# A change to a kernel

A Trainium2 kernel in raw Bass for eight cores. Each change is traced through the code before it is run; then its result is given, and at the end why.

## The inputs

From the reference program:

~~~python
kernel_name = 'mk_seq_postln_d1_jaxref_r4_c762b7'
~~~

The reference program's inputs, by name, type and shape, before any split over the cores:

~~~text
L0_attn_x: float32 [2, 2048, 256]
L0_attn_ln1_g: float32 [256]
L0_attn_ln1_b: float32 [256]
L0_attn_Wq: float32 [256, 1024]
L0_attn_Wk: float32 [256, 1024]
L0_attn_Wv: float32 [256, 1024]
L0_attn_Wo: float32 [1024, 256]
L0_attn_ln2_g: float32 [256]
L0_attn_ln2_b: float32 [256]
L0_attn_Wf1: float32 [256, 1024]
L0_attn_Wf2: float32 [1024, 256]
L0_ffn_q_w: float32 [256, 256]
L0_ffn_q_b: float32 [256]
L0_ffn_k_w: float32 [256, 128]
L0_ffn_k_b: float32 [128]
L0_ffn_v_w: float32 [256, 128]
L0_ffn_v_b: float32 [128]
L0_ffn_o_w: float32 [256, 256]
L0_ffn_o_b: float32 [256]
L0_ffn_router_w: float32 [256, 8]
L0_ffn_router_b: float32 [8]
L0_ffn_w1: float32 [8, 256, 512]
L0_ffn_b1: float32 [8, 512]
L0_ffn_w2: float32 [8, 512, 256]
L0_ffn_b2: float32 [8, 256]
~~~

## The kernel

This version passes the check below. Parts that the changes do not touch are left out, as marked.

~~~python
from contextlib import ExitStack
import concourse.bass as bass
from concourse import mybir
F32 = mybir.dt.float32
BF16 = mybir.dt.bfloat16
U32 = mybir.dt.uint32
F32R = mybir.dt.float32r
ACT = mybir.ActivationFunctionType
ALU = mybir.AluOpType
AX = mybir.AxisListType
P = 128
B, T, D = 2, 2048, 256
ST = 512
NT = ST // P
STEPS = T // ST
CORES = B * STEPS
DC = D // P
H = 16
DH = 64
PAIRS = H // 2
DF = 1024
FC = DF // P
LAT = D // 2
KPH = LAT // H
VW = KPH + 1
PARTS = 2
E = 8
EF = 2 * D
EC = EF // P
EPS_LN = 1e-5
EPS_DEN = 1e-6
def identity_matrix(eng, tile, done):
    eng.memset(tile, 0.0).then_inc(done, 1)
    eng.wait_ge(done, 1)
    eng.affine_select(out=tile, in_=tile, compare_op=ALU.not_equal, fill=1.0, base=0,
                      pattern=[[-1, P]], channel_multiplier=1).then_inc(done, 1)
class Steps:
    def __init__(self, sem):
        self.sem, self.n = sem, 0
    def mark(self, instruction):
        self.n += 1
        instruction.then_inc(self.sem, 1)
def linear_attention_stage(nc, a, scratch, x3_own):
    ctx = ExitStack()
    with ctx:
        def sb(name, shape, dt=F32):
            return ctx.enter_context(nc.sbuf_tensor(name, shape, dt))
        def bank(name):
            return ctx.enter_context(nc.psum_tensor(name, [P, 512], F32))
        def sem(name):
            return ctx.enter_context(nc.semaphore(name))
# ... lines 52 to 98 left out
        A = [bank("acc0"), bank("acc1")]
        TR = bank("turn")
        KQ = [bank("kq0"), bank("kq1")]
        Z = A + KQ
        QUERY_BANKS = Z + Z
        def query_bank(g, n):
            return NUM[n] if g == 0 and n < 2 else QUERY_BANKS[n]
        HIDDEN_BANKS = Z
        V2 = KQ[1]
        num_den = ctx.enter_context(nc.psum_tensor("num_den", [P, 1024], F32))
        NUM = [num_den[:, 512 * o:512 * o + 512] for o in range(2)]
        U = bank("upd")
        TURNED = [[TR, TR], [TR, NUM[1]], [TR, TR], NUM]
# ... lines 112 to 143 left out
        U_USES = 3 * NT
        FFN = [bank[:, 0:D] for bank in (NUM[0], NUM[1], U, TR)]
        SMALL = 16 * 8
        K_EARLY = 5
        block = ctx.enter_context(nc.Block())
        def by_chunk(t):
            return t.rearrange("(c p) n -> p c n", p=P)
        def staged(i):
            return kT[:, 4 * i:4 * i + 4, :].rearrange("p (c o) s -> p c (o s)", c=DC)
        xs = a["L0_attn_x"].rearrange("(n p) d -> p n d", p=P)
        @block.sync
        def _(sp):
# ... lines 156 to 165 left out
            def store_values(g):
                sp.wait_ge(v2_taken, g + 1)
                sp.dma_start(scratch["v"][:, g * NT:(g + 1) * NT, :], vst[:, :, :]).then_inc(v_stored, 16)
            sp.wait_ge(ones_made, 1)
            minus_ones = hidden_parts[:, :, :, :].rearrange("p a b s -> p (a b s)").bitcast(F32)
            sp.dma_start(scratch["k"][:, STACKED, :, :], minus_ones).then_inc(ones_stored, 16)
            sp.dma_start(scratch["q"][:, STACKED, :, :], minus_ones[:, 0:ST]).then_inc(ones_stored, 16)
            for g in range(STEPS + 1):
                if g < STEPS - 1:
                    store_values(g)
                sp.wait_ge(parts_ready, g + 1)
                for j in range(STACKED):
                    if g < STEPS:
                        sp.dma_start(scratch["k"][:, j, :, g * ST:(g + 1) * ST], parts[0][:, K_ROWS[j], :].bitcast(F32)).then_inc(parts_stored, 16)
                    else:
                        sp.dma_start(scratch["q"][:, j, :, :], parts[1][:, Q_ROWS[j], :].bitcast(F32)).then_inc(parts_stored, 16)
            store_values(STEPS - 1)
            sp.wait_ge(ones_stored, 16 * 2)
# ... lines 184 to 186 left out
        def _(pool):
# ... lines 188 to 190 left out
            pool.wait_ge(made, 2)
            pool.affine_select(out=ident[:, :], in_=ident[:, :], compare_op=ALU.not_equal, fill=1.0, base=0,
                               pattern=[[-1, P]], channel_multiplier=1).then_inc(made, 1)
            def root(k, g):
                pool.wait_ge(var_ready[k], g + 1)
                pool.tensor_tensor(rstd[:, :], var_eps[:, :], minus_half[:, :], ALU.pow).then_inc(rstd_ready[k], 1)
            def root1(k, tiles, done):
                pool.wait_ge(var_ready[k], done)
                pool.tensor_tensor(rstd1[:, tiles], var_eps1[:, tiles], minus_half[:, tiles], ALU.pow).then_inc(rstd_ready[k], 1)
            def load_x_norm(g):
                pool.wait_ge(norm_ready[0], g * NT)
                if g >= 3:
                    pool.wait_ge(proj_full, g - 2)
                    pool.wait_ge(v2_full, g - 2)
                pool.dma_start(x_norm[:, :, :], xs[:, g * NT:(g + 1) * NT, :]).then_inc(x_norm_ld, 16)
# ... lines 206 to 222 left out
            def load_x(g):
                pool.dma_start(x[:, :, :], xs[:, g * NT:(g + 1) * NT, :]).then_inc(x_ld, 16)
            def add_input(g):
                pool.wait_ge(norm_ready[1], g * NT + NT)
                pool.tensor_tensor(x1[:, :, :], x1[:, :, :], x[:, :, :], ALU.add).then_inc(skip_ready, 1)
                pool.wait_ge(skip_ready, g + 1)
# ... lines 229 to 244 left out
            pool.wait_ge(made, 4)
            pool.affine_select(out=causal[:, :], in_=causal[:, :], compare_op=ALU.is_ge, fill=0.0, base=0,
                               pattern=[[1, P]], channel_multiplier=-1).then_inc(made, 1)
            pool.wait_ge(made, 5)
# ... lines 249 to 252 left out
        W_ALL = 16 * 5
        @block.vector
        def _(v):
# ... lines 256 to 266 left out
            def split_feat(g, c):
                v.wait_ge(norm_taken[0], g * DC + c + 1)
                if g:
                    v.wait_ge(v_full, g * 2 * NT)
                own.mark(v.tensor_copy(feat_parts[:, 0, c, :], feat[:, c, :]))
                v.wait_ge(dve, own.n)
                v.tensor_tensor(feat_parts[:, 1, c, :], feat[:, c, :], feat_parts[:, 0, c, :], ALU.subtract).then_inc(feat_split, 1)
# ... lines 274 to 281 left out
            def normalise(k, g, src, dst):
                v.wait_ge(rstd_ready[k], g + 1)
                for t in range(NT):
                    v.tensor_scalar(dst[:, t, :], src(t), meanvar[:, t, 0:1], rstd[:, t:t + 1],
                                    ALU.subtract, ALU.mult).then_inc(norm_ready[k], 1)
# ... lines 287 to 296 left out
            def residual_statistics(g, tiles):
                statistics1(1, tiles, u_taken, lambda t: g * U_USES + (3 * t + 3 if t < NT - 1 else U_USES))
            def normalise1(k, tiles, done):
                v.wait_ge(rstd_ready[k], done)
                for t in tiles:
                    v.tensor_scalar(x3[:, t, :], y_tile(t), meanvar1[:, t, 0:1], rstd1[:, t:t + 1],
                                    ALU.subtract, ALU.mult).then_inc(norm_ready[k], 1)
            def phi_keys(g, n):
                v.wait_ge(k_exp, g * PAIRS + n + 1)
                v.scalar_tensor_tensor(kT[:, n, :], Z[n % 4][:, :], 0.0, ex[:, n % 2, :], ALU.max, ALU.add).then_inc(k_phi, 1)
            def phi_queries(g, n):
                v.wait_ge(q_exp, g * PAIRS + n + 1)
                v.scalar_tensor_tensor(qT[:, n, :], query_bank(g, n)[:, :], 0.0, ex[:, n % 2, :], ALU.max, ALU.add).then_inc(q_phi, 1)
            def mask(g, ch, q):
                v.wait_ge(kq_full, g * 16 + 4 * ch + q + 1)
                if g >= 2 and ch == 0 and q == 2:
                    v.wait_ge(v_stored, 16 * (g - 1))
                v.tensor_tensor(att[:, 8 * (q // 2) + q % 2:8 * (q // 2) + 8:2, :], KQ[q % 2][:, :].rearrange("p (h s) -> p h s", h=4),
                                causal[:, :].rearrange("p (o s) -> p o s", o=1).broadcast_to([P, 4, P]), ALU.mult).then_inc(masked, 1)
# ... lines 316 to 337 left out
            def residual(g, ch, use):
                v.wait_ge(u_full, g * U_USES + use + 1)
                if ch == 0:
                    v.wait_ge(x_ld, g * 16 + 16)
                v.tensor_tensor(x1[:, ch, :], U[:, 0:D], x[:, ch, :], ALU.add).then_inc(u_taken, 1)
            def next_values(g):
                v.wait_ge(v2_full, g + 1)
                if g:
                    v.wait_ge(v_stored, 16 * g)
                v.tensor_tensor(vst[:, :, :], V2[:, :].rearrange("p (t n) -> p t n", t=NT),
                                vb[:, :].rearrange("p (o n) -> p o n", o=1).broadcast_to([P, NT, LAT]), ALU.add).then_inc(v2_taken, 1)
            def split_first(g):
                v.wait_ge(proj_taken, g + 1)
                if 0 < g < STEPS:
                    v.wait_ge(parts_stored, 16 * STACKED * g)
                place = g // STEPS
                own.mark(v.tensor_copy(parts[place][:, 0, :], proj[:, place, :]))
            def split_others(g):
                place = g // STEPS
                v.wait_ge(dve, own.n)
                v.tensor_tensor(parts[place][:, 1, :], proj[:, place, :], parts[place][:, 0, :],
                                ALU.subtract).then_inc(parts_ready, 1)
            def keep_own(g):
                v.wait_ge(norm_ready[2], g * NT + NT)
                mine = own_step[:, g:g + 1]
                if g == 0:
                    v.tensor_scalar(x3_own[:, :, :], x3[:, :, :], mine, None, ALU.mult).then_inc(own_added, 1)
                else:
                    v.wait_ge(own_added, g)
                    v.scalar_tensor_tensor(x3_own[:, :, :], x3[:, :, :], mine, x3_own[:, :, :],
                                           ALU.mult, ALU.add).then_inc(own_added, 1)
            def split_feat2(g):
                for c in range(DC):
                    v.wait_ge(norm_taken[1], g * DC + c + 1)
                    own.mark(v.tensor_copy(feat2_parts[:, 0, c, :], feat2[:, c, :]))
                    v.wait_ge(dve, own.n)
                    v.tensor_tensor(feat2_parts[:, 1, c, :], feat2[:, c, :], feat2_parts[:, 0, c, :],
                                    ALU.subtract).then_inc(feat2_split, 1)
# ... lines 376 to 386 left out
            def x_tile(t):
                return x_norm[:, t, :]
            def y_tile(t):
                return y[:, t, :]
# ... lines 391 to 505 left out
        def _(s):
            for dst, name in ((ln1g, "L0_attn_ln1_g"), (ln1b, "L0_attn_ln1_b"), (ln2g, "L0_attn_ln2_g"), (ln2b, "L0_attn_ln2_b")):
                s.dma_start(dst[:, :], a[name].rearrange("(c p) -> p c", p=P),
                            allow_slow_non_contiguous=True).then_inc(small_ld, 16)
            s.dma_start(qb[:, :], a["L0_ffn_q_b"].rearrange("(h e d) -> h e d", h=H, e=2)[:, 0, :]
                        .rearrange("h (d o) -> h d o", o=1), allow_slow_non_contiguous=True).then_inc(small_ld, 16)
            s.dma_start(kb[:, :], a["L0_ffn_k_b"].rearrange("(p o) -> p o", o=1), allow_slow_non_contiguous=True).then_inc(small_ld, 16)
            s.dma_start(own_step[:, :], a["own_step"]).then_inc(small_ld, 16)
            s.dma_start(vb[:, :], a["L0_ffn_v_b"].rearrange("(o n) -> o n", o=1).broadcast_to([P, LAT])).then_inc(small_ld, 16)
            s.wait_ge(small_ld, SMALL)
            def take_turned(k, g, c, dst, gain=None, shift=None):
                s.wait_ge(norm_turned[k], g * DC + c + 1)
                if gain is None:
                    s.activation(dst[:, c, :], TURNED[k][c][:, :], ACT.Copy).then_inc(norm_taken[k], 1)
                else:
                    s.activation(dst[:, c, :], TURNED[k][c][:, :], ACT.Identity, bias=shift[:, c:c + 1], scale=gain[:, c:c + 1])\
                     .then_inc(norm_taken[k], 1)
            def exponential(full, done, g, n, use, bank):
                s.wait_ge(full, g * PAIRS + n + 1)
                s.activation(ex[:, n % 2, :], bank[:, :], ACT.Relu, scale=-1.0).then_inc(below_ready, 1)
                s.wait_ge(below_ready, use + 1)
                s.activation(ex[:, n % 2, :], ex[:, n % 2, :], ACT.Exp, scale=-1.0).then_inc(done, 1)
            def keys(g, ns):
                for n in ns:
                    if n >= 2:
                        s.wait_ge(k_phi, g * PAIRS + n - 1)
                    exponential(k_full, k_exp, g, n, g * 2 * PAIRS + n, Z[n % 4])
            def take_projection(g, bias):
                s.wait_ge(proj_full, g + 1)
                if 0 < g < STEPS:
                    s.wait_ge(parts_ready, g)
                s.activation(proj[:, g // STEPS, :], A[g // STEPS][:, :], ACT.Identity, bias=bias[:, :]).then_inc(proj_taken, 1)
            def take_values(g, ch, half):
                s.wait_ge(v_full, g * 8 + 2 * ch + half + 1)
                s.activation(vt[:, 8 * half:8 * half + 8, 0:DH], A[half][:, :].rearrange("p (h d) -> p h d", h=8),
                             ACT.Copy).then_inc(v_taken, 1)
            def take_outputs(g, ch, half):
                s.wait_ge(o_turned, g * 8 + 2 * ch + half + 1)
                s.activation(oT[:, 4 * half:4 * half + 4, :].rearrange("p f s -> p (f s)"), TR[:, :],
                             ACT.Copy).then_inc(o_taken, 1)
# ... lines 546 to 599 left out
        def _(pe):
            def turn(blocks, full, into=TR):
                for i, block_in in enumerate(blocks):
                    last = pe.transpose(into[:, i * P:(i + 1) * P], block_in, ident[:, :])
                last.then_inc(full, 1)
            def turn_norm(k, g, c, src):
                if k < 3:
                    pe.wait_ge(norm_ready[k], g * NT + NT)
                if c and TURNED[k][c] is TURNED[k][c - 1]:
                    pe.wait_ge(norm_taken[k], g * DC + c)
                turn([src[:, t, c * P:(c + 1) * P] for t in range(NT)], norm_turned[k], TURNED[k][c])
            def project(dst, lhs, rhs, full, chunks=DC):
                for c in range(chunks):
                    last = pe.matmul(dst, lhs(c), rhs(c), start=(c == 0), stop=(c == chunks - 1))
                last.then_inc(full, 1)
            def split_project(dst, lhs, rhs, full):
                products = [(c, i, j) for c in range(DC) for i, j in ((0, 0), (0, 1), (1, 0))]
                for k, (c, i, j) in enumerate(products):
                    last = pe.matmul(dst, lhs(i, c), rhs(j, c), start=(k == 0), stop=(k == len(products) - 1))
                last.then_inc(full, 1)
            def pair_projection(w, n, into, full):
                split_project(into[:, :], lambda i, c: w[:, i, c, n * P:(n + 1) * P],
                              lambda j, c: feat_parts[:, j, c, :], full)
            def key_projection(g, n):
# ... lines 624 to 630 left out
            def query_projection(g, n):
                if n == (0 if g else 2):
                    pe.wait_ge(k_phi, g * PAIRS + PAIRS)
                for before in range(n):
                    if query_bank(g, before) is query_bank(g, n):
                        pe.wait_ge(q_phi, g * PAIRS + before + 1)
                pair_projection(wq, n, query_bank(g, n), q_full)
# ... lines 638 to 651 left out
            def values(g, ch, half):
                for c in range(DC):
                    value_products(g, ch, half, c)
# ... lines 655 to 662 left out
            def scores(g, ch, half):
# ... lines 664 to 667 left out
                for i in range(4):
                    pair = 4 * half + i
                    for o in range(2):
                        rows = slice(o * DH, (o + 1) * DH)
                        last = pe.matmul(KQ[o][:, i * P:(i + 1) * P], kT[rows, pair, ch * P:(ch + 1) * P],
                                         qT[rows, pair, ch * P:(ch + 1) * P], start=True, stop=True)
                        if i == 3:
                            last.then_inc(kq_full, 1)
            def free_update_bank(g, use):
                if use or g:
                    pe.wait_ge(u_taken, g * U_USES + use)
            def state_update(g, ch, half, use):
# ... lines 680 to 682 left out
                for i in range(4):
                    for o in range(2):
                        h = 8 * half + 2 * i + o
                        last = pe.matmul(U[o * DH:(o + 1) * DH, i * (DH + 1):(i + 1) * (DH + 1)], kt[:, h, :],
                                         vt[:, h, :], start=True, stop=True)
                last.then_inc(u_full, 1)
            def output_pair(g, ch, half, i):
# ... lines 690 to 699 left out
                pair = 4 * half + i
                into = NUM[i // 2][:, (i % 2) * 2 * (DH + 1):(i % 2 + 1) * 2 * (DH + 1)]
                pe.matmul(into, qT[:, pair, ch * P:(ch + 1) * P], state[:, pair, :, :].rearrange("p o w -> p (o w)"),
                          start=True, stop=False)
                for o in range(2):
                    last = pe.matmul(into[:, o * (DH + 1):(o + 1) * (DH + 1)], att[:, 2 * pair + o, :], vt[:, 2 * pair + o, :],
                                     start=False, stop=(o == 1))
                if i == 3:
                    last.then_inc(nd_full, 1)
            def outputs(g, ch, half):
                for i in range(4):
                    output_pair(g, ch, half, i)
# ... lines 712 to 724 left out
            def attention_out(g, ch, use):
                free_update_bank(g, use)
                if g == 0 and ch == 0:
                    pe.wait_ge(w_ld, W_ALL)
                pe.wait_ge(o_taken, g * 8 + 2 * ch + 2)
                project(U[:, 0:D], lambda c: oT[:, c, :], lambda c: wo[:, c, :], u_full, PAIRS)
            def next_values(g):
                pe.wait_ge(norm_taken[2], g * DC + DC)
                for t in range(NT):
                    for c in range(DC):
                        last = pe.matmul(V2[:, t * LAT:(t + 1) * LAT], feat3[:, c, t * P:(t + 1) * P], vw[:, c, :],
                                         start=(c == 0), stop=(c == DC - 1))
                last.then_inc(v2_full, 1)
            def next_keys(g, taken):
                pe.wait_ge(norm_taken[2], g * DC + DC)
                pe.wait_ge(v_taken, taken)
                project(A[0][:, :], lambda c: kw[:, c, :], lambda c: feat3[:, c, :], proj_full)
            def own_queries():
                pe.wait_ge(norm_taken[3], DC)
                project(A[1][:, :], lambda c: qw[:, c, :], lambda c: feat[:, c, :], proj_full)
# ... lines 745 to 748 left out
                    def turn_another(c):
                        if c == 0:
                            pe.wait_ge(keys_taken, g * 8 + 2 * ch + 2)
                        if ch == NT - 2 and not first:
                            turn_norm(2, g - 1, c, x3)
                        if ch == NT - 1 and not last:
                            turn_norm(0, g + 1, c, xn)
# ... lines 756 to 815 left out
                    split_project(HIDDEN_BANKS[j % 4][:, :], lambda i, c: wf1[:, i, c, j * P:(j + 1) * P],
                                  lambda i, c: feat2_parts[:, i, c, :], hidden_full)
                def hidden_out(j):
                    pe.wait_ge(hidden_split, g * FC + j + 1)
                    if j == 0:
                        pe.wait_ge(o_ready, g * 8 + 8)
                        pe.wait_ge(u_taken, g * U_USES + U_USES)
                        pe.wait_ge(norm_taken[1], g * DC + DC)
                    for t in range(NT):
                        for k, (h, w) in enumerate(((0, 0), (0, 1), (1, 0))):
                            last_mm = pe.matmul(FFN[t], hidden_parts[:, j % 2, h, t * P:(t + 1) * P], wf2[:, w, j, :],
                                                start=(j == 0 and k == 0), stop=(j == FC - 1 and k == 2))
                        if j == FC - 1:
                            last_mm.then_inc(ffn_full, 1)
                    if j < FC - 1:
                        last_mm.then_inc(hidden_used, 1)
                for j in range(4):
                    hidden(j)
                for j in range(4, FC):
                    hidden_out(j - 4)
                    hidden(j)
                for j in range(FC - 4, FC):
                    hidden_out(j)
                    if j >= FC - 3 and j < FC - 1 and not last:
                        query_projection(g + 1, j - FC + 3)
            pe.wait_ge(made, 3)
            for c in range(DC):
                turn_norm(0, 0, c, xn)
            for n in range(PAIRS):
                if n % 4 == 0:
                    pe.wait_ge(in_split[0], n + 4)
                key_projection(0, n)
            pe.wait_ge(in_split[1], 8)
            pe.wait_ge(set_up, 2)
            for g in range(STEPS):
                body(g, g == 0, g == STEPS - 1)
            for c in range(DC):
                turn_norm(2, STEPS - 1, c, x3)
            pe.wait_ge(own_added, STEPS)
            for c in range(DC):
                turn_norm(3, 0, c, x3_own)
            next_keys(STEPS - 1, STEPS * 8)
            own_queries()
            next_values(STEPS - 1)
KEY_TILES = T // P
RG = 32
GROUPS = P // RG
UNITS = 2 * NT
VM = 32
PARTIALS = P // VM
QUADS = KEY_TILES // PARTIALS
SETS = 4
FOUR = 4
PT = 10
SHIFT_BANKS = 3
K_ROWS, Q_ROWS = (0, 1, 0), (0, 0, 1)
STACKED = len(K_ROWS)
RAW_ROWS = STACKED * KPH
LEAD = UNITS + 6
TURNED_AFTER = 2
SUMMED_AFTER = 6
def raw_slot(h, u):
    turns = max(h - 1, 0) + (1 if h and u >= TURNED_AFTER else 0)
    sums = max(h - 3, 0) + (1 if h >= 3 and u >= SUMMED_AFTER else 0)
    return h * UNITS + u + turns + sums
def turn_slot(h):
    return raw_slot(h + 1, TURNED_AFTER) - 1 if h < H - 1 else raw_slot(H - 1, UNITS - 1) + 1
def sum_slot(h):
    return raw_slot(h + 3, SUMMED_AFTER) - 1 if h < H - 3 else turn_slot(H - 1) + 1 + h - (H - 3)
class ExpertConstants:
    def __init__(self, nc, ctx):
        def sb(name, shape, dt=F32):
            return ctx.enter_context(nc.sbuf_tensor(name, shape, dt))
        self.ow, self.rw = sb("ow", [P, D]), sb("rw", [P, DC, E])
        self.ob, self.b1 = sb("ob", [P, DC]), sb("b1", [P, E, EC])
        self.rb, self.b2 = sb("rb", [P, NT, E]), sb("b2", [E, D])
        self.ident = sb("c_ident", [P, P])
        self.iota_i, self.iota = sb("iota_i", [P, E], mybir.dt.int32), sb("iota", [P, E])
        self.minus_half = sb("c_minus_half", [P, 1])
        self.ao = sb("ao", [LAT, ST])
        self.ld = ctx.enter_context(nc.semaphore("c_ld"))
        self.made = ctx.enter_context(nc.semaphore("c_made"))
        self.LD = 16 * (5 + NT)
def load_expert_constants(sp, a, ec):
    sp.dma_start(ec.ow[:, :], a["L0_ffn_o_w"][0:LAT, :]).then_inc(ec.ld, 16)
    sp.dma_start(ec.rw[:, :, :], a["L0_ffn_router_w"].rearrange("(c p) e -> p c e", p=P)).then_inc(ec.ld, 16)
    sp.dma_start(ec.b2[:, :], a["L0_ffn_b2"]).then_inc(ec.ld, 16)
    sp.dma_start(ec.ob[:, :], a["L0_ffn_o_b"].rearrange("(c p) -> p c", p=P),
                 allow_slow_non_contiguous=True).then_inc(ec.ld, 16)
    sp.dma_start(ec.b1[:, :, :], a["L0_ffn_b1"].rearrange("e (j p) -> p e j", p=P),
                 allow_slow_non_contiguous=True).then_inc(ec.ld, 16)
    for t in range(NT):
        sp.dma_start(ec.rb[:, t, :], a["L0_ffn_router_b"].rearrange("(o n) -> o n", o=1).broadcast_to([P, E])).then_inc(ec.ld, 16)
def make_expert_constants(pool, ec):
    pool.iota(ec.iota_i[:, :], pattern=[[1, E]], base=0, channel_multiplier=0).then_inc(ec.made, 1)
    pool.wait_ge(ec.made, 3)
    pool.tensor_copy(ec.iota[:, :], ec.iota_i[:, :]).then_inc(ec.made, 1)
    pool.memset(ec.minus_half[:, :], -0.5).then_inc(ec.made, 1)
    pool.wait_ge(ec.made, 5)
    pool.wait_ge(ec.ld, ec.LD)
def softmax_attention_stage(nc, a, scratch, w1, w2, ec):
    ctx = ExitStack()
    with ctx:
        def sb(name, shape, dt=F32):
            return ctx.enter_context(nc.sbuf_tensor(name, shape, dt))
        def ps(name, shape, dt=F32):
            return ctx.enter_context(nc.psum_tensor(name, shape, dt))
        def sem(name):
            return ctx.enter_context(nc.semaphore(name))
        qs = sb("qs", [P, SETS, ST], F32R)
        ks = sb("ks", [P, SETS, ST], F32R)
        v_all = sb("v_all", [P, KEY_TILES, H, VW])
        w_in = sb("w_in", [P, 2, FOUR, 512])
        v_in = w_in[:, 1, :, :].rearrange("p i (c n) -> p (i c) n", n=LAT)
        pt = sb("pt", [P, PT, ST])
        tops = sb("tops", [P, 2, 2, NT])
        top = sb("top", [NT, 2, P])
        top_rows = sb("top_rows", [NT, 2, 2, P], F32R)
        av_out = sb("av_out", [P, 2, ST])
        pick = sb("pick", [P, VW])
        sums = sb("sums", [P, H, NT, VW])
        ao_rows = w_in[:, (E - 2) % 2, 0, :].rearrange("p (t h d) -> p t h d", t=NT, h=H)
        shares = sb("shares", [P, H, NT, 1])
        S1 = [ps(f"raw{i}", [P, 1024]) for i in range(2)]
        S2 = [ps(f"shifted{i}", [P, 512]) for i in range(SHIFT_BANKS)]
        AV = ps("av", [P, 512])
        AO_TURNED = S2[0]
        stack_ld = [sem(f"stack_ld{h}") for h in range(H)]
        shift_ld = [sem(f"shift_ld{i}") for i in range(2)]
        w_ld = [sem(f"b_w_ld{i}") for i in range(2)]
        w_split = sem("w_split")
        picked, av_clear = sem("picked"), sem("av_clear")
        v_ld, v_set = sem("v_ld"), sem("v_set")
        slot_full, slot_taken = sem("slot_full"), sem("slot_taken")
        rows_high, rows_ready = sem("rows_high"), sem("rows_ready")
        shifted_full, exp_done = sem("shifted_full"), sem("exp_done")
        av_quad, av_taken = sem("av_quad"), sem("av_taken")
        shares_ready, ao_ready, ao_turned = sem("shares_ready"), sem("ao_ready"), sem("ao_turned")
        block = ctx.enter_context(nc.Block())
        STACK_LD = 16 * 2
        SHIFT_LD = 16 * 2 * GROUPS
        UNIT_SPLITS = 2 * FOUR
        @block.sync
        def _(sp):
            def load_stack(h):
                if h >= SETS:
                    sp.wait_ge(shifted_full, (h - SETS + 1) * KEY_TILES)
                sp.dma_start(qs[:, h % SETS, :].bitcast(F32), scratch["q"][h].rearrange("j d s -> (j d) s")
                             .rearrange("(o r) s -> o r s", o=1).broadcast_to([GROUPS, RG, ST])).then_inc(stack_ld[h], 16)
                sp.dma_start(ks[:, h % SETS, :].bitcast(F32), scratch["k"][h].rearrange("j d (g s) -> g (j d) s", g=GROUPS))\
                  .then_inc(stack_ld[h], 16)
            def load_shift(h):
                sp.wait_ge(rows_ready, h + 1)
                for g in range(GROUPS):
                    for i in range(2):
                        row = g * RG + RAW_ROWS + i
                        sp.dma_start(qs[row:row + 1, h % SETS, :].rearrange("o (t s) -> o t s", s=P).bitcast(F32),
                                     top_rows[:, h % 2, i, :].bitcast(F32)).then_inc(shift_ld[h % 2], 16)
            def load_weights(e):
                if e >= 2:
                    sp.wait_ge(w_split, (e - 1) * UNIT_SPLITS)
                elif e == 1:
                    sp.wait_ge(v_set, 2)
                sp.dma_start(w_in[:, e % 2, 0:2, :], a["L0_ffn_w1"][e].rearrange("(c p) n -> p c n", p=P)).then_inc(w_ld[e % 2], 16)
                sp.dma_start(w_in[:, e % 2, 2:4, :].rearrange("p i (j d) -> p (i j) d", d=D),
                             a["L0_ffn_w2"][e].rearrange("(j p) d -> p j d", p=P)).then_inc(w_ld[e % 2], 16)
            load_stack(0)
            sp.dma_start(v_in, scratch["v"]).then_inc(v_ld, 16)
            for h in range(1, SETS):
                load_stack(h)
            load_weights(0)
            load_expert_constants(sp, a, ec)
            load_weights(1)
            for h in range(H):
                load_shift(h)
                if h + SETS - 1 < H and h:
                    load_stack(h + SETS - 1)
                if h >= 2 and h % 2 == 0 and h // 2 + 1 < E:
                    load_weights(h // 2 + 1)
        @block.gpsimd
        def _(pool):
            pool.memset(v_all[:, :, :, :], 1.0).then_inc(v_set, 1)
            pool.memset(ec.ident[:, :], 0.0).then_inc(ec.made, 1)
            pool.wait_ge(ec.made, 1)
            pool.affine_select(out=ec.ident[:, :], in_=ec.ident[:, :], compare_op=ALU.not_equal, fill=1.0, base=0,
                               pattern=[[-1, P]], channel_multiplier=1).then_inc(ec.made, 1)
            pool.wait_ge(v_set, 1)
            pool.wait_ge(v_ld, 16)
            pool.tensor_copy(v_all[:, :, :, 0:KPH].rearrange("p c h d -> p (c h) d"),
                             v_in.rearrange("p c (h d) -> p (c h) d", d=KPH)).then_inc(v_set, 1)
            pool.memset(pick[:, :], 0.0).then_inc(picked, 1)
            for q in range(PARTIALS):
                pool.wait_ge(picked, q + 1)
                pool.affine_select(out=pick[:, :], in_=pick[:, :], compare_op=ALU.not_equal, fill=1.0, base=-q * VM,
                                   pattern=[[-1, VW]], channel_multiplier=1).then_inc(picked, 1)
            def split_weights(n):
                e, u = divmod(n, FOUR)
                if u == 0:
                    pool.wait_ge(w_ld[e % 2], 32 * (e // 2 + 1))
                w = w1[:, e, u, :, :] if u < 2 else w2[:, e, u - 2, :, :]
                pool.tensor_copy(w[:, 0, :], w_in[:, e % 2, u, :]).then_inc(w_split, 1)
                pool.wait_ge(w_split, n * 2 + 1)
                pool.tensor_tensor(w[:, 1, :], w_in[:, e % 2, u, :], w[:, 0, :], ALU.subtract).then_inc(w_split, 1)
            def split_tops(h):
                pool.wait_ge(slot_taken, turn_slot(h) + 1)
                if h >= 2:
                    pool.wait_ge(shift_ld[h % 2], h // 2 * SHIFT_LD)
                high, low = (top_rows[:, h % 2, i, :] for i in range(2))
                pool.tensor_copy(high, top[:, h % 2, :]).then_inc(rows_high, 1)
                pool.wait_ge(rows_high, h + 1)
                pool.tensor_tensor(low, top[:, h % 2, :], high, ALU.subtract).then_inc(rows_ready, 1)
            done = 0
            for h in range(H):
                split_tops(h)
                upto = min(E * FOUR, (h + 1) * E * FOUR // (H - 1))
                for n in range(done, upto):
                    split_weights(n)
                done = upto
            make_expert_constants(pool, ec)
        @block.vector
        def _(v):
            v.memset(AV[:, :], 0.0).then_inc(av_clear, 1)
            def maxima(h, u):
                tile, half = divmod(u, 2)
                n = raw_slot(h, u)
                v.wait_ge(slot_full, n + 1)
                v.tensor_reduce(tops[:, h % 2, half, tile:tile + 1], S1[n % 2][:, :], axis=AX.X, op=ALU.max).then_inc(slot_taken, 1)
            def take_rows(h):
                n = turn_slot(h)
                if h >= 2:
                    v.wait_ge(rows_ready, h - 1)
                v.wait_ge(slot_full, n + 1)
                v.tensor_reduce(top[:, h % 2, :], S1[n % 2][0:NT, 0:2 * P].rearrange("t (f s) -> t s f", f=2),
                                axis=AX.X, op=ALU.max).then_inc(slot_taken, 1)
            def take_sums(h):
                n = sum_slot(h)
                v.wait_ge(slot_full, n + 1)
                v.tensor_copy(sums[:, h, :, :], S1[n % 2][:, 0:NT * VW].rearrange("p (t w) -> p t w", t=NT)).then_inc(slot_taken, 1)
            def weigh_outputs(heads, count, done):
                v.wait_ge(slot_taken, sum_slot(heads.stop - 1) + 1)
                v.reciprocal(shares[:, heads, :, :], sums[:, heads, :, KPH:VW]).then_inc(shares_ready, 1)
                v.wait_ge(shares_ready, done)
                v.tensor_tensor(ao_rows[:, :, heads, :].rearrange("p t h d -> p h t d"), sums[:, heads, :, 0:KPH],
                                shares[:, heads, :, :].broadcast_to([P, count, NT, KPH]), ALU.mult).then_inc(ao_ready, 1)
            for h in range(H):
                for u in range(UNITS):
                    if h and u == TURNED_AFTER:
                        take_rows(h - 1)
                    if h >= 3 and u == SUMMED_AFTER:
                        take_sums(h - 3)
                    maxima(h, u)
            take_rows(H - 1)
            take_sums(H - 3)
            take_sums(H - 2)
            v.wait_ge(w_split, (E - 1) * UNIT_SPLITS)
            weigh_outputs(slice(0, H - 1), H - 1, 1)
            take_sums(H - 1)
            weigh_outputs(slice(H - 1, H), 1, 2)
            v.wait_ge(ao_turned, 1)
            v.tensor_copy(ec.ao[:, :], AO_TURNED[:, :]).then_inc(av_clear, 1)
            v.wait_ge(av_clear, 2)
        @block.scalar
        def _(s):
            def take_output(h):
                s.wait_ge(av_quad, (h + 1) * QUADS)
                if h >= 2:
                    s.wait_ge(slot_full, sum_slot(h - 2) + 1)
                s.activation(av_out[:, h % 2, :], AV[:, :], ACT.Copy).then_inc(av_taken, 1)
            for r in range(H * KEY_TILES):
                s.wait_ge(shifted_full, r + 1)
                if r >= PT:
                    s.wait_ge(av_quad, (r - PT) // PARTIALS + 1)
                s.activation(pt[:, r % PT, :], S2[r % SHIFT_BANKS][:, :], ACT.Exp, scale=KPH ** -0.5).then_inc(exp_done, 1)
                if r % KEY_TILES == 2 and r >= KEY_TILES:
                    take_output(r // KEY_TILES - 1)
            take_output(H - 1)
        @block.tensor
        def _(pe):
            def free_slot(n):
                if n >= 2:
                    pe.wait_ge(slot_taken, n - 1)
                return S1[n % 2]
            def raw(h, u):
                tile, half = divmod(u, 2)
                if u == 0:
                    pe.wait_ge(stack_ld[h], STACK_LD)
                into = free_slot(raw_slot(h, u))
                for part in range(2):
                    g = 2 * half + part
                    rows = slice(g * RG, g * RG + RAW_ROWS)
                    last = pe.matmul(into[:, part * 512:(part + 1) * 512], qs[rows, h % SETS, tile * P:(tile + 1) * P],
                                     ks[rows, h % SETS, :], start=True, stop=True)
                last.then_inc(slot_full, 1)
            def turn_tops(h):
                pe.wait_ge(slot_taken, raw_slot(h, UNITS - 1) + 1)
                into = free_slot(turn_slot(h))
                if h == 0:
                    pe.wait_ge(ec.made, 2)
                for half in range(2):
                    last = pe.transpose(into[0:NT, half * P:(half + 1) * P], tops[:, h % 2, half, :], ec.ident[:, :])
                last.then_inc(slot_full, 1)
            def sum_parts(h):
                pe.wait_ge(av_taken, h + 1)
                into = free_slot(sum_slot(h))
                if h == 0:
                    pe.wait_ge(picked, PARTIALS + 1)
                for t in range(NT):
                    last = pe.matmul(into[:, t * VW:(t + 1) * VW], av_out[:, h % 2, t * P:(t + 1) * P], pick[:, :],
                                     start=True, stop=True)
                last.then_inc(slot_full, 1)
            def ahead(i):
                h, u = divmod(i, UNITS)
                if h < H:
                    raw(h, u)
                if 1 <= h <= H and u == TURNED_AFTER - 1:
                    turn_tops(h - 1)
                if 3 <= h <= H + 1 and u == SUMMED_AFTER - 1:
                    sum_parts(h - 3)
            def shifted(r):
                if r >= H * KEY_TILES:
                    return
                h, c = divmod(r, KEY_TILES)
                i, g = divmod(c, GROUPS)
                if c == 0:
                    pe.wait_ge(shift_ld[h % 2], (h // 2 + 1) * SHIFT_LD)
                if r >= SHIFT_BANKS:
                    pe.wait_ge(exp_done, r - SHIFT_BANKS + 1)
                rows = slice(g * RG, g * RG + RAW_ROWS + 2)
                pe.matmul(S2[r % SHIFT_BANKS][:, :], ks[rows, h % SETS, i * P:(i + 1) * P], qs[rows, h % SETS, :],
                          start=True, stop=True).then_inc(shifted_full, 1)
            def weigh(k):
                h, quad = divmod(k, QUADS)
                if k == 0:
                    pe.wait_ge(av_clear, 1)
                    pe.wait_ge(v_set, 2)
                if quad == 0 and h:
                    pe.wait_ge(av_taken, h)
                for q in range(PARTIALS):
                    r = k * PARTIALS + q
                    pe.wait_ge(exp_done, r + 1)
                    last = pe.matmul(AV[q * VM:q * VM + VW, :], v_all[:, q * (T // GROUPS // P) + quad, h, :],
                                     pt[:, r % PT, :], start=(quad == 0), stop=(quad == QUADS - 1))
                last.then_inc(av_quad, 1)
            for i in range(LEAD):
                ahead(i)
            shifted(0)
            shifted(1)
            for k in range(H * QUADS):
                at = k * PARTIALS
                shifted(at + 2)
                ahead(LEAD + 2 * k)
                shifted(at + 3)
                if k:
                    weigh(k - 1)
                shifted(at + 4)
                ahead(LEAD + 2 * k + 1)
                shifted(at + 5)
            weigh(H * QUADS - 1)
            sum_parts(H - 1)
            pe.wait_ge(ao_ready, 2)
            for t in range(NT):
                last = pe.transpose(AO_TURNED[:, t * P:(t + 1) * P], ao_rows[:, t, :, :].rearrange("p h d -> p (h d)"), ec.ident[:, :])
            last.then_inc(ao_turned, 1)
def experts_stage(nc, scratch, ec, x3, w1, w2, out):
    ctx = ExitStack()
    with ctx:
        def sb(name, shape, dt=F32):
            return ctx.enter_context(nc.sbuf_tensor(name, shape, dt))
        def bank(name):
            return ctx.enter_context(nc.psum_tensor(name, [P, 512], F32))
        def sem(name):
            return ctx.enter_context(nc.semaphore(name))
        ow, rw, ob, b1, rb, b2 = ec.ow, ec.rw, ec.ob, ec.b1, ec.rb, ec.b2
        ident, iota, minus_half = ec.ident, ec.iota, ec.minus_half
        aoT = ec.ao
        moe, res = sb("moe", [P, NT, D]), sb("res", [P, NT, D])
        mlaT = sb("mlaT", [P, DC, ST])
        mla_parts = sb("mla_parts", [P, 2, DC, ST], F32R)
        logits = sb("logits", [P, NT, E])
        probs = sb("probs", [P, NT, E])
        small = sb("small", [P, NT])
        weight_sum = sb("weight_sum", [P, NT])
        best = sb("best", [P, NT, 8])
        best_at = sb("best_at", [P, NT, 8], U32)
        at_f = sb("at_f", [P, NT, 2])
        weight = sb("weight", [P, NT, 2])
        chosen = sb("chosen", [P, 2, NT, E])
        comb = sb("comb", [P, NT, E])
        combT = sb("combT", [E, ST])
        gelu = sb("gelu", [P, 2, ST])
        h1 = sb("h1", [P, 2, 2, EC, ST], F32R)
        stats = sb("c_stats", [P, NT, 6])
        meanvar = sb("c_meanvar", [P, NT, 2])
        var_eps, rstd = sb("c_var_eps", [P, NT]), sb("c_rstd", [P, NT])
        A = [bank("h1_0"), bank("h1_1")]
        H2 = [bank(f"h2_{t}") for t in range(NT)]
        R, CT = bank("router"), bank("comb_ps")
        out_stored = sem("out_stored")
        acc_full, acc_taken = sem("c_acc_full"), sem("c_acc_taken")
        mla_split = sem("mla_split")
        h1_split = sem("h1_split")
        h2_full, h2_taken = sem("h2_full"), sem("h2_taken")
        logits_full, logits_ready, exp_ready, comb_ready = (sem(n) for n in ("logits_full", "logits_ready", "c_exp", "comb_ready"))
        combT_full, combT_ready = sem("combT_full"), sem("combT_ready")
        var_ready, rstd_ready, res_ready = sem("c_var"), sem("c_rstd_ready"), sem("res_ready")
        dve = sem("c_dve")
        A_USES, H2_USES = DC + E * EC, (E + 1) * NT
        BIAS_AT = 3
        def h2_use(e):
            return NT * (BIAS_AT if e is None else e + (e >= BIAS_AT))
        PRODUCTS = ((0, 0), (0, 1), (1, 0))
        block = ctx.enter_context(nc.Block())
        @block.gpsimd
        def _(pool):
            for t in range(NT):
                pool.wait_ge(var_ready, t + 1)
                pool.tensor_tensor(rstd[:, t:t + 1], var_eps[:, t:t + 1], minus_half[:, :], ALU.pow).then_inc(rstd_ready, 1)
        @block.sync
        def _(sp):
            outs = out.rearrange("(n p) d -> p n d", p=P)
            for t in range(NT):
                sp.wait_ge(res_ready, t + 1)
                sp.dma_start(outs[:, t, :], res[:, t, :]).then_inc(out_stored, 16)
            sp.wait_ge(out_stored, 16 * NT)
        @block.vector
        def _(v):
            own = Steps(dve)
            def step(instruction):
                own.mark(instruction)
                v.wait_ge(dve, own.n)
            def by_expert(column):
                return column.rearrange("p (t o) -> p t o", o=1).broadcast_to([P, NT, E])
            def split(high, low, src, done):
                step(v.tensor_copy(high, src))
                v.tensor_tensor(low, src, high, ALU.subtract).then_inc(done, 1)
            def split_mla():
                for c in range(DC):
                    v.wait_ge(acc_taken, c + 1)
                    split(mla_parts[:, 0, c, :], mla_parts[:, 1, c, :], mlaT[:, c, :], mla_split)
            def split_hidden(e, j):
                v.wait_ge(acc_taken, DC + e * EC + j + 1)
                if e >= 2 and j == 0:
                    v.wait_ge(h2_full, h2_use(e - 2) + NT)
                split(h1[:, e % 2, 0, j, :], h1[:, e % 2, 1, j, :], gelu[:, j % 2, :], h1_split)
            def route():
                v.wait_ge(logits_full, 1)
                step(v.tensor_tensor(logits[:, :, :], R[:, 0:NT * E].rearrange("p (t e) -> p t e", t=NT), rb[:, :, :], ALU.add))
                step(v.tensor_reduce(small[:, :], logits[:, :, :], axis=AX.X, op=ALU.max))
                v.tensor_tensor(logits[:, :, :], logits[:, :, :], by_expert(small[:, :]), ALU.subtract).then_inc(logits_ready, 1)
                v.wait_ge(exp_ready, 1)
                step(v.tensor_reduce(small[:, :], probs[:, :, :], axis=AX.X, op=ALU.add))
                step(v.reciprocal(small[:, :], small[:, :]))
                own.mark(v.tensor_tensor(probs[:, :, :], probs[:, :, :], by_expert(small[:, :]), ALU.mult))
                v.wait_ge(dve, own.n)
                for t in range(NT):
                    own.mark(v.max(best[:, t, :], probs[:, t, :]))
# ... lines 1272 to 1286 left out
            def combine(e):
                if e == 0:
                    v.wait_ge(comb_ready, 1)
                for t in range(NT):
                    combine_tile(e, t)
# ... lines 1292 to 1304 left out
            def weights():
                v.tensor_tensor(comb[:, :, :], chosen[:, 0, :, :], chosen[:, 1, :, :], ALU.add).then_inc(comb_ready, 1)
            def twice_input():
                step(v.tensor_tensor(x3[:, :, :], x3[:, :, :], x3[:, :, :], ALU.add))
            def statistics(t):
                v.wait_ge(h2_taken, H2_USES - NT + t + 1)
                step(v.scalar_tensor_tensor(res[:, t, :], moe[:, t, :], 0.3, x3[:, t, :], ALU.mult, ALU.add))
                step(v.bn_stats(stats[:, t, :], res[:, t, :]))
                step(v.bn_aggr(meanvar[:, t, :], stats[:, t, :]))
                v.tensor_scalar(var_eps[:, t:t + 1], meanvar[:, t, 1:2], EPS_LN, None, ALU.add).then_inc(var_ready, 1)
            def normalise(t):
                v.wait_ge(rstd_ready, t + 1)
                v.tensor_scalar(res[:, t, :], res[:, t, :], meanvar[:, t, 0:1], rstd[:, t:t + 1],
                                ALU.subtract, ALU.mult).then_inc(res_ready, 1)
            split_mla()
            route()
            weights()
            for e in range(E):
                for j in range(EC):
                    split_hidden(e, j)
                if e == BIAS_AT - 1:
                    v.wait_ge(combT_full, 1)
                    v.tensor_copy(combT[:, :], CT[0:E, :]).then_inc(combT_ready, 1)
                if e == BIAS_AT + 1:
                    combine(None)
                if e >= 1:
                    combine(e - 1)
            twice_input()
            for t in range(NT):
                combine_tile(E - 1, t)
                statistics(t)
                if t:
                    normalise(t - 1)
            normalise(NT - 1)
        @block.scalar
        def _(s):
            for c in range(DC):
                s.wait_ge(acc_full, c + 1)
                s.activation(mlaT[:, c, :], A[c][:, :], ACT.Identity, bias=ob[:, c:c + 1]).then_inc(acc_taken, 1)
            s.wait_ge(logits_ready, 1)
            s.activation(probs[:, :, :], logits[:, :, :], ACT.Exp).then_inc(exp_ready, 1)
            for e in range(E):
                for j in range(EC):
                    chunk = e * EC + j
                    s.wait_ge(acc_full, DC + chunk + 1)
                    if chunk >= 2:
                        s.wait_ge(h1_split, chunk - 1)
                    s.activation(gelu[:, j % 2, :], A[j % 2][:, :], ACT.Gelu, bias=b1[:, e, j:j + 1]).then_inc(acc_taken, 1)
        @block.tensor
        def _(pe):
            def front():
                for c in range(DC):
                    pe.matmul(A[c][:, :], ow[:, c * P:(c + 1) * P], aoT[:, :], start=True, stop=True).then_inc(acc_full, 1)
                pe.wait_ge(acc_taken, DC)
                for t in range(NT):
                    for c in range(DC):
                        last = pe.matmul(R[:, t * E:(t + 1) * E], mlaT[:, c, t * P:(t + 1) * P], rw[:, c, :],
                                         start=(c == 0), stop=(c == DC - 1))
                last.then_inc(logits_full, 1)
            def hidden(e):
                for j in range(EC):
                    pe.wait_ge(acc_taken, DC + e * EC + j - 1)
                    for c in range(DC):
                        if e == 0 and j == 0:
                            pe.wait_ge(mla_split, c + 1)
                        for i, (w, m) in enumerate(PRODUCTS):
                            last = pe.matmul(A[j % 2][:, :], w1[:, e, c, w, j * P:(j + 1) * P], mla_parts[:, m, c, :],
                                             start=(c == 0 and i == 0), stop=(c == DC - 1 and i == len(PRODUCTS) - 1))
                    last.then_inc(acc_full, 1)
            def free_h2(use):
                if use >= NT:
                    pe.wait_ge(h2_taken, use - NT + 1)
            def turn_weights():
                pe.wait_ge(comb_ready, 1)
                for t in range(NT):
                    last = pe.transpose(CT[0:E, t * P:(t + 1) * P], comb[:, t, :], ident[:, :])
                last.then_inc(combT_full, 1)
            def second_biases():
                pe.wait_ge(combT_ready, 1)
                for t in range(NT):
                    free_h2(h2_use(None) + t)
                    pe.matmul(H2[t][:, 0:D], combT[:, t * P:(t + 1) * P], b2[:, :], start=True, stop=True).then_inc(h2_full, 1)
            def expert_out(e):
                pe.wait_ge(h1_split, (e + 1) * EC)
                for t in range(NT):
                    free_h2(h2_use(e) + t)
                    for j in range(EC):
                        for i, (h, w) in enumerate(PRODUCTS):
                            last = pe.matmul(H2[t][:, 0:D], h1[:, e % 2, h, j, t * P:(t + 1) * P],
                                             w2[:, e, j // 2, w, (j % 2) * D:(j % 2 + 1) * D],
                                             start=(j == 0 and i == 0), stop=(j == EC - 1 and i == len(PRODUCTS) - 1))
                    last.then_inc(h2_full, 1)
            front()
            hidden(0)
            for e in range(1, E):
                hidden(e)
                expert_out(e - 1)
                if e == BIAS_AT - 1:
                    turn_weights()
                if e == BIAS_AT:
                    second_biases()
            expert_out(E - 1)
def post_ln_block(nc, a, out):
    scratch = {
        "k": nc.dram_tensor("k_parts", [H, STACKED + 1, KPH, T], F32).ap(),
        "v": nc.dram_tensor("v_scratch", [P, T // P, LAT], F32).ap(),
        "q": nc.dram_tensor("q_parts", [H, STACKED + 1, KPH, ST], F32).ap(),
    }
    with nc.sbuf_tensor("x3_own", [P, NT, D], F32) as x3_own:
        linear_attention_stage(nc, a, scratch, x3_own)
        with (
            nc.sbuf_tensor("w1", [P, E, DC, 2, EF], F32R) as w1,
            nc.sbuf_tensor("w2", [P, E, 2, 2, EF], F32R) as w2,
            ExitStack() as small,
        ):
            ec = ExpertConstants(nc, small)
            softmax_attention_stage(nc, a, scratch, w1, w2, ec)
            experts_stage(nc, scratch, ec, x3_own, w1, w2, out)
_WEIGHTS = ["L0_attn_" + n for n in ("ln1_g", "ln1_b", "Wq", "Wk", "Wv", "Wo", "ln2_g", "ln2_b", "Wf1", "Wf2")] + \
           ["L0_ffn_" + n for n in ("q_w", "q_b", "k_w", "k_b", "v_w", "v_b", "o_w", "o_b", "router_w", "router_b",
                                    "w1", "b1", "w2", "b2")]
def kernel(**inputs):
    import numpy as np
    import concourse.bacc as bacc
    from concourse.bass_utils import run_bass_kernel_spmd
    nc = bacc.Bacc("TRN2", target_bir_lowering=False, num_devices=CORES)
    weights = {f"in_{name}": np.ascontiguousarray(inputs[name]) for name in _WEIGHTS}
    aps = {name: nc.dram_tensor(f"in_{name}", weights[f"in_{name}"].shape, F32, kind="ExternalInput").ap()
           for name in _WEIGHTS}
    aps["L0_attn_x"] = nc.dram_tensor("in_x", [T, D], F32, kind="ExternalInput").ap()
    aps["own_step"] = nc.dram_tensor("in_own_step", [P, STEPS], F32, kind="ExternalInput").ap()
    out = nc.dram_tensor("out", [ST, D], F32, kind="ExternalOutput").ap()
    post_ln_block(nc, aps, out)
    x = np.asarray(inputs["L0_attn_x"])
    in_maps = []
    for core in range(CORES):
        batch, step = divmod(core, STEPS)
        own_step = np.zeros((P, STEPS), np.float32)
        own_step[:, step] = 1.0
        in_maps.append({**weights, "in_x": np.ascontiguousarray(x[batch]), "in_own_step": own_step})
    r = run_bass_kernel_spmd(nc, in_maps, core_ids=list(range(CORES)))
    return np.concatenate([r.results[core]["out"] for core in range(CORES)]).reshape(B, T, D)
~~~

## The check

Each version is built for the chip and then run in the instruction-level simulator with its race detector on. The run must end, and the outputs must be finite and agree with the reference within bounds. A version can fail by a data race, a semaphore race, a deadlock, NaN or inf, wrong values, a read of memory that it has not written, or a refusal by the build. The simulator fills memory that was never written with NaN and refuses most reads of bytes that still belong to an earlier tile. The race detector takes semaphore waits and drains, with what follows from them, as order. Queue order serves between TensorE's matmuls and transposes, except in the row-tile case below; on another engine it does not order a compute instruction's write after an earlier compute instruction's read, whatever the distance. It also counts as data races, when nothing orders them, two engines on one PSUM bank and 32-partition quadrant, reads included; two matmuls from different row tiles of one tiling mode into one bank and quadrant; and two Pool instructions in which different Q7 cores both read or both write the same 16 partitions, the cores being counted from each operand's start partition. A wait on an engine's compute instruction covers its earlier compute instructions. Most reads of SBUF or PSUM bytes last written under another tensor's name are refused, padding included.

## Change 1, to the kernel above

~~~diff
--- before.py
+++ after.py
@@ -913,7 +913,7 @@
     pool.memset(ec.minus_half[:, :], -0.5).then_inc(ec.made, 1)
     pool.wait_ge(ec.made, 5)
     pool.wait_ge(ec.ld, ec.LD)
-def softmax_attention_stage(nc, a, scratch, w1, w2, ec):
+def softmax_attention_stage(nc, a, scratch, w1, w2, ec, x3_own):
     ctx = ExitStack()
     with ctx:
         def sb(name, shape, dt=F32):
@@ -980,8 +980,10 @@
                 sp.dma_start(w_in[:, e % 2, 2:4, :].rearrange("p i (j d) -> p (i j) d", d=D),
                              a["L0_ffn_w2"][e].rearrange("(j p) d -> p j d", p=P)).then_inc(w_ld[e % 2], 16)
             load_stack(0)
+            sp.wait_ge(stack_ld[0], STACK_LD)
+            load_stack(1)
             sp.dma_start(v_in, scratch["v"]).then_inc(v_ld, 16)
-            for h in range(1, SETS):
+            for h in range(2, SETS):
                 load_stack(h)
             load_weights(0)
             load_expert_constants(sp, a, ec)
@@ -1156,8 +1158,17 @@
                     last = pe.matmul(AV[q * VM:q * VM + VW, :], v_all[:, q * (T // GROUPS // P) + quad, h, :],
                                      pt[:, r % PT, :], start=(quad == 0), stop=(quad == QUADS - 1))
                 last.then_inc(av_quad, 1)
+            def keep_warm():
+                pe.matmul(S2[0][:, :], x3_own[:, 0, 0:P], x3_own[:, 0:2, :].rearrange("p t d -> p (t d)"), start=True, stop=True)
+            def fill(k):
+                h, u = divmod(LEAD + 2 * k + 1, UNITS)
+                if h < H:
+                    into = free_slot(raw_slot(h, u))
+                    now = k // QUADS
+                    pe.matmul(into[:, 0:512], ks[:, now % SETS, 0:P], qs[:, now % SETS, :], start=True, stop=True)
             for i in range(LEAD):
                 ahead(i)
+                keep_warm()
             shifted(0)
             shifted(1)
             for k in range(H * QUADS):
@@ -1168,6 +1179,7 @@
                 if k:
                     weigh(k - 1)
                 shifted(at + 4)
+                fill(k)
                 ahead(LEAD + 2 * k + 1)
                 shifted(at + 5)
             weigh(H * QUADS - 1)
@@ -1418,7 +1430,7 @@
             ExitStack() as small,
         ):
             ec = ExpertConstants(nc, small)
-            softmax_attention_stage(nc, a, scratch, w1, w2, ec)
+            softmax_attention_stage(nc, a, scratch, w1, w2, ec, x3_own)
             experts_stage(nc, scratch, ec, x3_own, w1, w2, out)
 _WEIGHTS = ["L0_attn_" + n for n in ("ln1_g", "ln1_b", "Wq", "Wk", "Wv", "Wo", "ln2_g", "ln2_b", "Wf1", "Wf2")] + \
            ["L0_ffn_" + n for n in ("q_w", "q_b", "k_w", "k_b", "v_w", "v_b", "o_w", "o_b", "router_w", "router_b",
~~~

### Trace

1. The diff, hunk by hunk.
- `softmax_attention_stage` takes `x3_own`, the SBUF tensor [P, 4, 256] F32 of the outer scope; the call passes it.
- SP: `sp.wait_ge(stack_ld[0], STACK_LD)` and then `load_stack(1)` come before the `v_in` DMA; the loop now starts at h = 2.
- PE: `keep_warm()` writes bank `S2[0]` from `x3_own`; it is called after each of the LEAD `ahead(i)`.
- PE: `fill(k)` writes `S1[n % 2][:, 0:512]` from `ks[:, now % SETS, 0:P]` and `qs[:, now % SETS, :]`; it is called between `shifted(at + 4)` and `ahead(LEAD + 2 * k + 1)`. Neither new matmul increments a semaphore.

2. The SP hunk. STACK_LD = 32 and `load_stack(0)` raises `stack_ld[0]` by 16 twice, so the wait ends without help from another engine. Stacks 0, 1, 2, 3 are each loaded once into sets 0 to 3, and the `h >= SETS` wait does not apply. PE's `wait_ge(stack_ld[h], STACK_LD)` keeps its counts. `v_in` shares no bytes with `qs` or `ks`. Only time is lost here.

3. `keep_warm`. The stationary operand is `x3_own[:, 0, 0:P]`, 128 columns; the moving one is `x3_own[:, 0:2, :]`, 2 * 256 = 512 columns. The output is 512 fp32, one bank. Both inputs are F32 in SBUF from partition 0. Who wrote the bytes? `keep_own(g)` on Vector in the first stage, under the same tensor; PE waited there on `own_added >= STEPS` before it turned `x3_own`. `twice_input` writes x3 only in the later stage.
Can `S2[0]` collide? All LEAD = 8 + 6 = 14 calls precede `shifted(0)`. Scalar first reads `S2[0]` after `shifted_full >= 1`, which `shifted(0)` raises, and a wait on an engine's compute instruction covers its earlier compute instructions. `shifted(0)` has start=True and replaces the data; PE matmuls complete in program order. keep_warm uses all 128 rows and `shifted` a 32-row tile, so they are not two row tiles of one mode.

4. The slot that `fill` writes. k = 0: `divmod(15, 8)` = (1, 7), and `raw_slot(1, 7)` = 8 + 7 + 0 + 1 = 16. `free_slot(16)` waits for `slot_taken >= 15`, so slot 14, the last user of `S1[0]`, has been read. The following `ahead(15)` calls `raw(1, 7)`, which takes the same slot, waits for the same value, and overwrites the bank's 512 columns with start=True before `slot_full` rises.
Middle, k = 27: 14 + 54 + 1 = 69, (8, 5), slot 64 + 5 + 8 + 5 = 82; the wait is for 81 and raw reuses it. The sum at `SUMMED_AFTER - 1` = 5 comes after the raw in `ahead`, so it does not take this slot first.
Last, k = 56: 127 = (15, 7); k = 57 gives h = 16 and nothing is issued. The added wait is the one the next raw makes anyway, so no cycle arises. Vector's maxima wait for slot n + 1 in `slot_full`, after fill and raw.

5. Initialisation of the operands. STACKED + 1 = 4 and KPH = 8, so `(j d)` is 32 rows per group and 4 groups cover 128 partitions in both `qs` and `ks`. Rows 24 to 31 hold the minus ones, and `load_shift` replaces rows 24 and 25 of each group in `qs`. No unwritten row is read. Both operands are F32R, as in `shifted`.
Is the load of head `now` complete? QUADS = 16 / 4 = 4. For k = 0, `shifted(0)` waited for `shift_ld[0] >= 128`; for k = 4, `shifted(16)` was issued in the trip k = 3 and waited for `shift_ld[1] >= 128`. So the writes before the read are ordered.

6. Are the writes after the read ordered too? The next writer of set `now % 4` is `load_stack(now + 4)`, whose guard is `sp.wait_ge(shifted_full, (h - SETS + 1) * KEY_TILES)`. For h = 4 that is `shifted_full >= 16`, met when `shifted(15)` completes.
Trip by trip for now = 0:
- k = 0: fill follows `shifted(4)`; `shifted(15)` is still to come.
- k = 2: fill follows `shifted(12)`; same.
- k = 3: at = 12. Order: `shifted(14)`, `ahead(20)`, `shifted(15)`, `weigh(2)`, `shifted(16)`, `fill(3)`, `ahead(21)`. Here `now = 3 // 4` = 0, and fill reads `ks[:, 0, 0:P]` and `qs[:, 0, :]` after `shifted(15)` raised the count to 16.
So the guard does not cover `fill(3)`.

7. Does anything else hold back `load_stack(4)` until `fill(3)`? SP reaches it in the loop at h = 1, after `load_shift(1)`, which waits for `rows_ready >= 2`. Pool's `split_tops(1)` waits for `slot_taken >= turn_slot(1) + 1`. `turn_tops(1)` is issued inside `ahead(17)` (h = 2, u = 1), in the trip k = 1, two trips before. Its `top_rows` depend on nothing later. The earlier SP items of h = 0 and h = 1 wait only for `rows_ready`. No wait of SP names anything PE issues after `shifted(15)`.
In the other direction, does `fill(3)` wait for the DMA? Its wait is `slot_taken` for slot `raw_slot(2, 5)` = 22, so 21, by Vector. `stack_ld[4]` is awaited by PE only at `raw(4, 0)`, i = 32, in the trip k = 9. Neither order exists.

8. The overlap is in bytes: `load_stack(4)` writes all 128 partitions of `qs[:, 0, :]` and `ks[:, 0, :]`; fill reads all of the first and columns 0 to 127 of the second. The same pair recurs at k = 7 with `load_stack(5)` (guard 32), up to k = 47 with `load_stack(15)` (guard 192). At k = 51 and 55 no stack reload exists. The result of the read is discarded, since raw overwrites it, so values stay right; the access is still unordered.

9. Weighing. Slots, banks, initialisation, keep_warm and the SP reorder all hold. The finding is the fill of each head's last trip, issued after the increment that releases its set to the reloading DMA. It lies in the wait structure and not in timing, so the race detector should report SP's write to `qs`/`ks` set 0 against the PE read. No deadlock, NaN or wrong value is expected before it. The forecast is a data race.

Verdict before the run: it fails with a data race (chance of passing: 4 in 100).

### Result

The version failed with a data race.

~~~text
RaceCondition: Single-core race (core 0)
READ(qs) without proper synchronization with prior op WRITE(qs) that updates stack_ld4 to 16, but this READ only waited on stack_ld4 >= 0. The prior op is SDMA packets on HWDGE queue of SP (qSPDynamicHW) engines 0,1,2,3 (#67 on engine 0).
Prior Instruction I-5341 :  SP DMACopy wait:S[shifted_full]>=16 out=[dt.float32@qs_set:[[2048, 128], [1, 1], [1, 512]]] in=[dt.float32@q_parts_set+65536:[[0, 4], [512, 32], [1, 512]]] queue=qSPDynamicHW mode=Copy oob_is_err=True cce_op=AluOpType.bypass single_packet=False ant_dge_precooked=False  update:S[stack_ld4]+=16
Current Instruction I-7046 :  PE Matmult wait:S[slot_taken]>=22 out=[dt.float32@raw1_set:[[1024, 128], [1, 512]]] in=[dt.float32r@qs_set:[[2048, 128], [1, 512]], dt.float32r@ks_set:[[2048, 128], [1, 128]]] start_tensor_calc=True stop_tensor_calc=True tile_size=(128, 128) tile_position=(0, 0) 
~~~

## Trying a fix

Step 6 found it: the Matmult is `fill(3)`, reading set 0; the DMACopy, waiting for `shifted_full` >= 16, is `load_stack(4)`. `raw_slot(2, 5)` is 23, not step 7's 22, hence `raw1` and the wait for 22. The head must follow `shifted(at + 4)`: `(k + 1) // QUADS`.

~~~diff
--- before.py
+++ after.py
@@ -1165,5 +1165,5 @@
                 if h < H:
                     into = free_slot(raw_slot(h, u))
-                    now = k // QUADS
+                    now = (k + 1) // QUADS
                     pe.matmul(into[:, 0:512], ks[:, now % SETS, 0:P], qs[:, now % SETS, :], start=True, stop=True)
             for i in range(LEAD):
~~~

`fill(3)` now reads head 1, whose loads PE awaited before `shifted(16)`; its set is released only at `shifted(31)`, issued later. Each other last trip shifts likewise, and `fill(56)` reads head 14. Trips within a head keep their operands. No wait or count changes, so no new deadlock arises. The remaining risk is a race that the first message hid, perhaps at the full-height writes to the `S1` or `S2` banks. Chance of passing: 92 in 100.

The patched version passed the check.

The run confirms that the patched version satisfies the check; the patched version was not run on a chip. The patch cures the fault with no wait or count added, and the added matmuls stay; only the head read in each last trip changes. "The head must follow" is too strong: issuing `fill(k)` before `shifted(at + 3)` would also put the old read ahead of the releasing increment, though no run tested that.

## Why change 1 failed

The deciding rule is in the check: a wait on an engine's compute instruction covers that instruction and its earlier compute instructions, and nothing issued later. Before the change, the matmuls that read a head's set all came no later than the `shifted` call whose count releases it. SP's guard in `load_stack` therefore covered them all.

Only the order is at fault. The racing read feeds columns that the next `raw` overwrites with `start=True` before `slot_full` rises, and the Trainium skill's page "PSUM — Partial Sum Buffer" states that such a matmul overwrites. A chip was not run.

The trace in hindsight. The forecast was right. Step 6 decided it by setting `fill(3)` after `shifted(15)` against the guard of 16, and step 7 excluded any other wait. Step 7's wrong slot number, corrected in the try, leaves its conclusion unaffected, since Vector's count reaches 22, as it reaches 21, without waiting for `load_stack(4)`.

Step 9 is too wide where it speaks of "each head's last trip": as step 8 says, k = 51 and k = 55 have no reload to race with.

The pass of the patched version settles, for the checker, the doubts about `keep_warm` in `S2[0]`, the `S1` slots and the early `load_stack(1)`, taken together. The trace named no second fault. Step 5's minus ones rest on left-out lines, since the code that fills them is not printed; both versions share it.

To carry over. When a matmul is added that reads a rotating buffer, find the increment that releases that buffer to its reload, and check in the last trip of each round whether the new read is issued before or after the instruction carrying it. A read issued after it is a fault only where no other wait orders the read and the reload.
